# A change to a kernel

A Trainium2 kernel in Tile. Each change is traced through the code before it is run; then its result is given, and at the end why.

## The inputs

From the reference program:

~~~python
kernel_name = 'mk_macaron_d1_jaxref_r4_8deaf8'
~~~

The reference program's inputs, by name, type and shape:

~~~text
L0_attn_h: float32 [2, 2048, 256]
L0_attn_down_w: float32 [64, 256]
L0_attn_up_w: float32 [256, 64]
L0_attn_conv_w: float32 [3, 64, 4]
L0_attn_conv_b: float32 [3, 64]
L0_attn_Wr_w: float32 [3, 64, 64]
L0_attn_Wr_b: float32 [3, 64]
L0_attn_Wi_w: float32 [3, 64, 64]
L0_attn_Wi_b: float32 [3, 64]
L0_attn_log_a: float32 [3, 64]
L0_attn_out_w: float32 [3, 64, 64]
L0_attn_norm_w: float32 [3, 64]
L0_ffn_Wr: float32 [256, 8]
L0_ffn_br: float32 [8]
L0_ffn_ln_g: float32 [256]
L0_ffn_ln_b: float32 [256]
L0_ffn_W1: float32 [8, 256, 1024]
L0_ffn_b1: float32 [8, 1024]
L0_ffn_W2: float32 [8, 1024, 256]
L0_ffn_b2: float32 [8, 256]
~~~

## The kernel

This version passes the check below. Parts that the changes do not touch are left out, as marked.

~~~python
from contextlib import ExitStack
import concourse.bass as bass
import concourse.tile as tile
from concourse import mybir
from concourse._compat import with_exitstack
F32 = mybir.dt.float32
BF16 = mybir.dt.bfloat16
I32 = mybir.dt.int32
AF = mybir.ActivationFunctionType
ALU = mybir.AluOpType
AX = mybir.AxisListType
PSUM = bass.MemoryType.PSUM
DRAM = bass.MemoryType.DRAM
P = 128
B, L, D = 2, 2048, 256
T = B * L
NT = T // P
G = 4
NG = NT // G
C = D // P
EPS = 1e-5
E, F = 8, 1024
FC = F // P
TS = 256
SN = TS // P
GT = G * P // B
NJ = (T + E * (TS - 1)) // TS
NS = NJ * TS
CH = 64
NL, KC = 3, 4
W1ROW = C * F + FC
W2ROW = FC * D + D
NH = NS // P
XA = 260
X_M, X_S, X_G = 256, 258, 259
FAR = 2 * T
GONE = 2 * E * P
SHIFT = TS.bit_length() - 1
C_ID, C_TRI, C_ONE, C_BLK, C_RST, C_DESC, C_EV, C_P = 0, 128, 256, 384, 386, 426, 434, 435
C_IO, C_TI = 436, 436 + 128
C_N = C_TI + NT
P_G, P_B, P_WR, P_BR = 0, 2, 4, 20
P_CW, P_CB, P_RB, P_IB, P_LA, P_NW = 28, 40, 43, 46, 49, 52
P_N = 55
def opened_by(n):
    return min(NJ, (n + E * (TS - 1)) // TS)
def filled_by(n):
    return max(0, -(-(n - E * (TS - 1)) // TS)) if n < T else NJ
@with_exitstack
def macaron_kernel(
    ctx: ExitStack,
    tc: tile.TileContext,
    x_in: bass.AP,
    w1_rows: bass.AP,
    w2_rows: bass.AP,
    consts: bass.AP,
    params: bass.AP,
    down: bass.AP,
    up: bass.AP,
    rec: bass.AP,
    out: bass.AP,
):
    nc = tc.nc
    cpool = ctx.enter_context(tc.tile_pool(name="const", bufs=1))
    xpool = ctx.enter_context(tc.tile_pool(name="x", bufs=3))
    lpool = ctx.enter_context(tc.tile_pool(name="ln", bufs=1))
    tpool = ctx.enter_context(tc.tile_pool(name="tmp", bufs=1))
    wp = ctx.enter_context(tc.tile_pool(name="w", bufs=2))
    hp = ctx.enter_context(tc.tile_pool(name="h", bufs=2))
    psum = ctx.enter_context(tc.tile_pool(name="ps", bufs=1, space=PSUM))
    dpool = ctx.enter_context(tc.tile_pool(name="slots", bufs=1, space=DRAM))
    BANKS = {"ph": 3, "py": 1, "c0": 2, "c1": 2}
    def bank(tag, shape, name):
        return psum.tile(shape, F32, tag=tag, name=name, bufs=BANKS[tag])
    cst = cpool.tile([P, C_N], F32, tag="cst", name="cst")
    par = cpool.tile([P, P_N], F32, tag="par", name="par")
    nc.scalar.dma_start(out=cst, in_=consts)
    nc.scalar.dma_start(out=par, in_=params)
    def load_group(dst, src, g):
        for b in range(B):
            r0 = b * L + g * GT
            n0 = b * GT // P
            nc.sync.dma_start(
                out=dst[:, n0 : n0 + GT // P, 0 : src.shape[1]],
                in_=src[r0 : r0 + GT, :].rearrange("(n p) d -> p n d", p=P),
            )
    def store_group(dst, src, g):
        made = []
        for b in range(B):
            r0 = b * L + g * GT
            n0 = b * GT // P
            made.append(
                nc.sync.dma_start(
                    out=dst[r0 : r0 + GT, :].rearrange("(n p) d -> p n d", p=P),
                    in_=src[:, n0 : n0 + GT // P, :],
                )
            )
        return made
    def group_tile():
        return xpool.tile([P, G, XA], F32, tag="xg", name="xg")
    ident = cst[:, C_ID : C_ID + P]
    ones = cst[:, C_ONE : C_ONE + P]
    iota = cst[:, C_IO : C_IO + P]
    zero_one = cst[:, C_RST : C_RST + E * (1 + G)]
    power = cpool.tile([P, 2 * G], F32, tag="power", name="power")
    nc.vector.memset(power, -0.5)
    tri_b = cpool.tile([P, P], BF16, tag="tri_b", name="tri_b")
    nc.vector.tensor_copy(tri_b, cst[:, C_TRI : C_TRI + P])
    ones_b = cpool.tile([P, P], BF16, tag="ones_b", name="ones_b")
    nc.vector.memset(ones_b, 1.0)
    xa = [dpool.tile([T, XA], F32, tag=f"xa{k}", name=f"xa{k}") for k in range(2)]
    x1 = dpool.tile([T, 2 * D], F32, tag="x1", name="x1")
    XB = 3
    xes = []
    for i in range(XB):
        xe = cpool.tile([P, SN, XA], F32, tag=f"xe{i}", name=f"xe{i}")
        nc.gpsimd.memset(xe, 0.0)
        xes.append(xe)
    wr_c = cpool.tile([P, C, E], F32, tag="wr_c", name="wr_c")
    pm = bank("c0", [P, E], "pm_c")
    for c in range(C):
        nc.tensor.matmul(
# ... lines 123 to 128 left out
    class Lane:
        def __init__(self, g):
            self.lane = g % 2
        def tile(self, shape, name, dt=F32, bufs=None):
            few = 2 if len(shape) > 1 and shape[-1] * (shape[-2] if len(shape) > 2 else 1) <= 64 else 1
            return lpool.tile(shape, dt, tag=f"{name}_{self.lane}", name=name, bufs=bufs or few)
        def bank(self, shape, name):
            return bank(f"c{self.lane}", shape, name)
    def transposed(src, both, lane):
        uT = lane.tile([P, C, G * P], "uT")
        for c in range(C):
            tp = lane.bank([P, G * P], "tp")
            for n in range(G):
                nc.tensor.transpose(tp[:, n * P : (n + 1) * P], src[:, n, c * P : (c + 1) * P], ident)
            if c == 0 or not both:
                nc.scalar.copy(uT[:, c, :], tp)
            else:
                nc.vector.tensor_copy(uT[:, c, :], tp)
        return uT
    def small(shape, name, dt=F32):
        return tpool.tile(shape, dt, tag=name, name=name)
    class Route:
        def __init__(self, k, by_fill):
            self.k = k
            self.by_fill = by_fill
            self.stores = []
            self.idx, self.wrow = [], []
            self.sum = None
            self.before = self.group_state()
            for v in self.before[:4]:
                nc.gpsimd.memset(v[:, :, 0], 0.0)
            for v in self.before[4:]:
                nc.gpsimd.memset(v, 0.0)
        def group_state(self):
            st = [
                lpool.tile([P, E, 1 + G], dt, tag=name, name=name, bufs=4)
                for name, dt in (("oh", BF16), ("tiles", I32), ("fills", I32), ("at", F32))
            ]
            for name in ("number", "number_f"):
                st.append(lpool.tile([P, 1], F32, tag=name, name=name, bufs=4))
            return st
        def rank_bank(self, lane, shape, name):
            return lane.bank(shape, name) if self.k else bank("ph", shape, name)
        def add(self, g, xg):
            lane = Lane(g)
            st = lane.tile([P, G, 6], "st")
            for n in range(G):
                nc.vector.bn_stats(out=st[:, n, :], in_=xg[:, n, 0:D])
                nc.vector.bn_aggr(out=xg[:, n, X_M : X_M + 2], in_=st[:, n, :])
            ve = lane.tile([P, 2, G], "ve")
            var = xg[:, :, X_M + 1]
            nc.vector.tensor_scalar(ve[:, 0, :], var, EPS, None, ALU.add)
            nc.vector.tensor_scalar(ve[:, 1, :], var, 1.0 + EPS, EPS * EPS, ALU.mult, ALU.add)
            rs = lane.tile([P, 2, G], "rs")
            nc.gpsimd.tensor_tensor(rs, ve, power.rearrange("p (a n) -> p a n", n=G), ALU.pow)
            nc.gpsimd.tensor_copy(xg[:, :, X_S], rs[:, 1, :])
            xT = transposed(xg, False, lane)
            pl = lane.bank([E, G * P], "pl")
            for c in range(C):
                nc.tensor.matmul(pl, lhsT=wr_c[:, c, :], rhs=xT[:, c, :], start=(c == 0), stop=(c == C - 1))
            lT = lane.tile([E, G * P], "lT")
            nc.scalar.copy(lT, pl)
# ... lines 191 to 193 left out
            def tile4(name):
                return lane.tile([P, G, E], name)
            def each(v):
                return v[:, :, None].to_broadcast([P, G, E])
# ... lines 198 to 202 left out
            m = lane.tile([P, 3, G], "m")
# ... lines 204 to 224 left out
            nc.vector.tensor_tensor(mine.rearrange("p e i -> p i e"), eq, each(m[:, 2, :]), ALU.is_equal)
            def flat(v):
                return v.rearrange("p e i -> p (e i)")
            def wide(name, dt=F32):
                return lane.tile([P, E, G], name, dt)
            sums = lane.tile([P, E, 1 + G], "sums", BF16)
            nc.vector.tensor_tensor_scan(flat(sums), zero_one, flat(oh), 0.0, ALU.mult, ALU.add)
            nc.gpsimd.tensor_copy(after[0][:, :, 0], sums[:, :, G])
            rk = self.rank_bank(lane, [P, 2, E, G], "rk")
            nc.tensor.matmul(rk[:, 0], lhsT=ones_b, rhs=sums[:, :, 1 : 1 + G], start=True, stop=True)
            nc.tensor.matmul(rk[:, 1], lhsT=ones_b, rhs=sums[:, :, 0:G], start=True, stop=False)
            nc.tensor.matmul(rk[:, 1], lhsT=tri_b, rhs=mine, start=False, stop=True)
            full = wide("full", I32)
            nc.vector.tensor_scalar(full, rk[:, 0], float(TS - 1), None, ALU.add)
            now = tiles[:, :, 1 : 1 + G]
            nc.vector.tensor_scalar(now, full, SHIFT, None, ALU.arith_shift_right)
            nc.gpsimd.tensor_copy(after[1][:, :, 0], tiles[:, :, G])
            opened = lane.tile([P, G, E], "opened")
            nc.vector.tensor_tensor(opened.rearrange("p i e -> p e i"), now, tiles[:, :, 0:G], ALU.subtract)
            count = lane.tile([P, G, E], "count")
# ... lines 245 to 256 left out
            new = lane.tile([P, E, 1 + G], "new")
# ... lines 258 to 265 left out
            back, step = wide("back"), wide("step")
            nc.vector.tensor_tensor(back, new[:, :, 0:G], new[:, :, 1 : 1 + G], ALU.subtract)
            nc.vector.tensor_tensor(step, back, old, ALU.mult)
            nc.vector.tensor_tensor(step, step, new[:, :, 1 : 1 + G], ALU.add)
            nc.vector.tensor_tensor(step, step, th, ALU.subtract)
            nc.vector.scalar_tensor_tensor(step, step, float(TS), place, ALU.mult, ALU.add)
            nc.vector.tensor_tensor(step, step, mine, ALU.mult)
            slot_f = lane.tile([P, G], "slot_f")
            nc.vector.tensor_reduce(slot_f, step.rearrange("p e i -> p i e"), AX.X, ALU.add)
            slot = lane.tile([P, 3, G], "slot", I32)
            nc.vector.tensor_scalar(slot[:, 0, :], slot_f, -float(TS), None, ALU.add)
            nc.vector.tensor_scalar(slot[:, 1, :], slot[:, 0, :], P - 1, None, ALU.bitwise_and)
            nc.vector.tensor_scalar(slot[:, 2, :], slot[:, 0, :], 7, None, ALU.arith_shift_right)
            lh = lane.tile([P, 2, G], "lh")
            nc.vector.tensor_copy(lh, slot[:, 1:3, :])
            col = lane.tile([P, G, 2, NH], "col", BF16)
            hit = lane.tile([P, G, NH], "hit", BF16)
            nc.vector.tensor_tensor(
                hit,
                lh[:, 1, :, None].to_broadcast([P, G, NH]),
                iota[:, None, 0:NH].to_broadcast([P, G, NH]),
                ALU.is_equal,
            )
            nc.vector.tensor_tensor(
                col[:, :, 0, :],
                hit,
                cst[:, C_TI + g * G : C_TI + (g + 1) * G, None].to_broadcast([P, G, NH]),
                ALU.mult,
            )
            nc.vector.tensor_scalar(col[:, :, 1, :], hit, cst[:, C_P : C_P + 1], None, ALU.mult)
            pairs = lane.tile([P, 2, 1 + G, E], "pairs")
            n = G * E
            if not self.by_fill:
                nc.gpsimd.tensor_copy(pairs[:, 0, 0:G, :], at[:, :, 1 : 1 + G].rearrange("p e i -> p i e"))
            else:
# ... lines 301 to 305 left out
                filled = lane.tile([P, 1 + G, E], "filled")
# ... lines 307 to 312 left out
                turn = lane.tile([P, 1 + G, E], "turn")
# ... lines 314 to 331 left out
                )
                slots_of = pairs[:, 1, 0:G, :].rearrange("p i e -> p e i")
                nc.vector.tensor_tensor(slots_of, opened.rearrange("p i e -> p e i"), back, ALU.mult)
                nc.vector.tensor_tensor(slots_of, slots_of, new[:, :, 1 : 1 + G], ALU.add)
            kinds = 2 if self.by_fill else 1
            pt = self.rank_bank(lane, [(1 + G) * E, 2], "pt")
            for a in range(kinds):
                nc.tensor.matmul(
                    pt[0:n, a : a + 1],
# ... lines 341 to 345 left out
            of_pair = lane.tile([(1 + G) * E, 2], "of_pair")
            nc.vector.tensor_scalar(of_pair[0:n, 0:kinds], pt[0:n, 0:kinds], 1.0 / P, None, ALU.mult)
            by_turn = lane.tile([(1 + G) * E, 2, NJ], "by_turn")
            for a, v in ((0, cst[0:n, C_EV : C_EV + 1]), (1, of_pair[0:n, 1:2]))[0:kinds]:
                nc.vector.tensor_scalar(
                    by_turn[0:n, a, :], iota[0:n, 1 : 1 + NJ], of_pair[0:n, 0:1], v, ALU.is_equal, ALU.mult
                )
            got = self.rank_bank(lane, [P, 2 * NH + 2 * NJ], "got")
            for i in range(G):
                row = lane.tile([P, P], "row", BF16, 4)
                nc.vector.tensor_scalar(row, iota, lh[:, 0, i : i + 1], None, ALU.is_equal)
                nc.tensor.matmul(
                    got[:, 0 : 2 * NH],
                    lhsT=row,
                    rhs=col[:, i, :, :].rearrange("p a b -> p (a b)"),
                    start=(i == 0),
                    stop=(i == G - 1),
                )
            nc.tensor.matmul(
                got[:, 2 * NH : 2 * NH + kinds * NJ],
                lhsT=ones[0:n, :],
                rhs=by_turn[0:n, 0:kinds, :].rearrange("p a j -> p (a j)"),
                start=True,
                stop=True,
            )
            before = self.sum
            self.sum = cpool.tile([P, 2 * NH + 2 * NJ], F32, tag=f"sum{g % 2}", name="sum")
            cols = slice(0, 2 * NH + kinds * NJ)
            if g == 0:
                nc.vector.tensor_copy(self.sum[:, cols], got[:, cols])
            else:
                nc.vector.tensor_tensor(self.sum[:, cols], before[:, cols], got[:, cols], ALU.add)
            self.pi = self.sum[:, 0 : 2 * NH].rearrange("p (a c) -> p a c", a=2)
            self.turns = self.sum[:, 2 * NH :].rearrange("p (a j) -> p a j", a=2)
        def ready(self, upto, group):
            j0 = len(self.idx)
            n = upto - j0
            if n <= 0:
                return
            def part(shape, name, dt=F32):
                return cpool.tile(shape, dt, tag=f"{name}{self.k}_{j0}", name=name)
            wrow = part([P, n], "wrow", I32)
            nc.vector.tensor_scalar(
                wrow, self.turns[:, 0, j0:upto], cst[:, C_P : C_P + 1], float(GONE), ALU.add, ALU.add
            )
            idx = part([P, n, SN], "idx", I32)
            token = small([P, NJ, SN], "token")
            flat = token.rearrange("p j h -> p (j h)")
            nc.vector.tensor_scalar(flat, self.pi[:, 0, :], float(P), None, ALU.mult)
            nc.vector.tensor_tensor(flat, flat, self.pi[:, 1, :], ALU.add)
            if not self.by_fill:
                nc.vector.tensor_scalar(idx, token, float(FAR), None, ALU.add)
            else:
                mine = small([P, NJ, NJ], "mine")[:, 0:n, :]
                nc.vector.tensor_tensor(
                    mine,
                    self.turns[:, 1, j0:upto, None].to_broadcast([P, n, NJ]),
                    iota[:, None, 1 : 1 + NJ].to_broadcast([P, n, NJ]),
                    ALU.is_equal,
                )
                got = small([P, SN, NJ], "got")[:, :, 0:n]
                for h in range(SN):
                    its = small([P, NJ, NJ], f"its{h}")[:, 0:n, :]
                    nc.vector.tensor_tensor(
                        its, mine, token[:, None, :, h].to_broadcast([P, n, NJ]), ALU.mult
                    )
                    nc.vector.tensor_reduce(got[:, h, :], its, AX.X, ALU.add)
                nc.vector.tensor_scalar(idx.rearrange("p j h -> p h j"), got, float(FAR), None, ALU.add)
            for j in range(n):
                self.idx.append((idx[:, j, :], group))
                self.wrow.append(wrow[:, j : j + 1])
    def gathered(r, j):
        xe = xes[j % XB]
        idx, group = r.idx[j]
        for n in range(SN):
            got = nc.gpsimd.indirect_dma_start(
                out=xe[:, n, :],
                out_offset=None,
                in_=xa[r.k][:],
                in_offset=bass.IndirectOffsetOnAxis(ap=idx[:, n : n + 1], axis=0),
                bounds_check=T - 1,
                oob_is_err=False,
            )
            for later in r.stores[group + 1 :]:
                for store in later:
                    tc.declare_no_dep(got.ins, store.ins, reason="other rows")
        w1 = wp.tile([P, W1ROW], F32, tag="w1", name="w1")
        w2 = wp.tile([P, W2ROW], F32, tag="w2", name="w2")
        for w, rows in ((w1, w1_rows), (w2, w2_rows)):
            nc.gpsimd.indirect_dma_start(
                out=w[:],
                out_offset=None,
                in_=rows,
                in_offset=bass.IndirectOffsetOnAxis(ap=r.wrow[j], axis=0),
                bounds_check=E * P - 1,
                oob_is_err=False,
            )
        z = hp.tile([P, SN, D], F32, tag="z", name="z")
        for n in range(SN):
            nc.vector.tensor_scalar(
                z[:, n, :],
                xe[:, n, 0:D],
                xe[:, n, X_M : X_M + 1],
                xe[:, n, X_S : X_S + 1],
                ALU.subtract,
                ALU.mult,
            )
        tp = bank("ph", [P, C, TS], "tpe")
        for c in range(C):
            for n in range(SN):
                nc.tensor.transpose(tp[:, c, n * P : (n + 1) * P], z[:, n, c * P : (c + 1) * P], ident)
        xT = hp.tile([P, C, TS], F32, tag="xT", name="xT")
        for c in range(C):
            nc.vector.tensor_scalar(
                xT[:, c, :],
                tp[:, c, :],
                par[:, P_G + c : P_G + c + 1],
                par[:, P_B + c : P_B + c + 1],
                ALU.mult,
                ALU.add,
            )
        return xe, xT, w1, w2
    def expert_tile(r, j, tile_in, dst, normed, ahead):
        W = 2 * D if normed else D
        xe, xT, w1, w2 = tile_in
        hT = hp.tile([P, FC, TS], F32, tag="hT", name="hT")
        for f2 in range(FC // 2):
            ph = bank("ph", [P, 2, TS], "ph")
            for q in range(2):
                f = 2 * f2 + q
                for c in range(C):
                    nc.tensor.matmul(
                        ph[:, q, :],
                        lhsT=w1[:, c * F + f * P : c * F + (f + 1) * P],
                        rhs=xT[:, c, :],
                        start=(c == 0),
                        stop=(c == C - 1),
                    )
            for q in range(2):
                f = 2 * f2 + q
                b1 = w1[:, C * F + f : C * F + f + 1]
                if f2 % 2 == 0:
                    nc.scalar.activation(hT[:, f, :], ph[:, q, :], AF.Relu, bias=b1)
                else:
                    nc.vector.tensor_scalar(hT[:, f, :], ph[:, q, :], b1, 0.0, ALU.add, ALU.max)
        made = ahead()
        py = bank("py", [P, SN, D], "py")
        for n in range(SN):
            for f in range(FC):
                nc.tensor.matmul(
                    py[:, n, :],
                    lhsT=hT[:, f, n * P : (n + 1) * P],
                    rhs=w2[:, f * D : (f + 1) * D],
                    start=(f == 0),
                    stop=(f == FC - 1),
                )
        ye = hp.tile([P, SN, 2 * D], F32, tag="ye", name="ye")
        nc.vector.tensor_tensor(
            ye[:, :, 0:D], py, w2[:, None, FC * D : FC * D + D].to_broadcast([P, SN, D]), ALU.add
        )
        for n in range(SN):
            nc.vector.scalar_tensor_tensor(
                ye[:, n, 0:D], ye[:, n, 0:D], xe[:, n, X_G : X_G + 1], xe[:, n, 0:D], ALU.mult, ALU.add
            )
        if normed:
            st = hp.tile([P, SN, 6], F32, tag="st", name="st")
            mv = hp.tile([P, SN, 2], F32, tag="mv", name="mv")
            for n in range(SN):
                nc.vector.bn_stats(out=st[:, n, :], in_=ye[:, n, 0:D])
                nc.vector.bn_aggr(out=mv[:, n, :], in_=st[:, n, :])
            ve = hp.tile([P, SN], F32, tag="ve", name="ve")
            nc.vector.tensor_scalar(ve, mv[:, :, 1], EPS, None, ALU.add)
            rs = hp.tile([P, SN], F32, tag="rs", name="rs")
            nc.gpsimd.tensor_tensor(rs, ve, power[:, 0:SN], ALU.pow)
            for n in range(SN):
                nc.vector.tensor_scalar(
                    ye[:, n, D:W], ye[:, n, 0:D], mv[:, n, 0:1], rs[:, n : n + 1], ALU.subtract, ALU.mult
                )
        for n in range(SN):
            nc.gpsimd.indirect_dma_start(
                out=dst,
                out_offset=bass.IndirectOffsetOnAxis(ap=r.idx[j][0][:, n : n + 1], axis=0),
                in_=ye[:, n, 0:W],
                in_offset=None,
                bounds_check=T - 1,
                oob_is_err=False,
            )
        return made
    first = Route(0, False)
    for g in range(NG):
        xg = group_tile()
        load_group(xg, x_in, g)
        first.add(g, xg)
    first.ready(NJ, NG - 1)
    down_sb = cpool.tile([P, C, CH], F32, tag="down", name="down_sb")
    up_sb = cpool.tile([P, D], F32, tag="up", name="up_sb")
    rec_sb = cpool.tile([P, NL, 3, P], F32, tag="rec", name="rec_sb")
    nc.sync.dma_start(out=down_sb, in_=down)
    nc.sync.dma_start(out=up_sb, in_=up)
    nc.sync.dma_start(out=rec_sb, in_=rec)
    la = par[:, P_LA : P_LA + NL]
    def channel(name, n=NL):
        return cpool.tile([P, n], F32, tag=name, name=name)
# ... lines 549 to 551 left out
    nc.scalar.activation(w, av, AF.Exp, scale=-1.0)
# ... lines 553 to 569 left out
    PAD = KC - 1
    tails = []
    state = []
    for l in range(NL):
        tl = cpool.tile([P, PAD], F32, tag=f"tail{l}", name=f"tail{l}")
        nc.gpsimd.memset(tl, 0.0)
        tails.append(tl)
        h = cpool.tile([P, 1], F32, tag=f"state{l}", name=f"state{l}")
        nc.gpsimd.memset(h, 0.0)
        state.append(h)
    CT = GT // P
    class Chunk(Lane):
        def __init__(self, g):
            super().__init__(g)
            self.g = g
        def big(self, name):
            return self.tile([P, GT], name)
        def inputs(self, l):
            xb = self.tile([P, PAD + GT], f"xb{l}")
            nc.gpsimd.tensor_copy(xb[:, 0:PAD], tails[l])
            return xb
        def keep(self, l):
            nc.gpsimd.tensor_copy(tails[l], self.xb[:, GT : GT + PAD])
        def down(self):
            self.xb = self.inputs(0)
            self.xu = self.tile([P, G, 2 * D], "xu")
            load_group(self.xu, x1[:], self.g)
            uT = transposed(self.xu[:, :, D : 2 * D], True, self)
            pd = self.bank([P, GT], "pd")
            for b in range(B):
                half = slice(b * CH, (b + 1) * CH)
                for c in range(C):
                    nc.tensor.matmul(
                        pd[half, :],
                        lhsT=down_sb[:, c, :],
                        rhs=uT[:, c, b * GT : (b + 1) * GT],
                        start=(c == 0),
                        stop=(c == C - 1),
                    )
            nc.scalar.copy(self.xb[:, PAD : PAD + GT], pd)
            self.keep(0)
        def layer(self, l):
            def col(at):
                return par[:, at + l : at + l + 1]
            def cw(k):
                return par[:, P_CW + l * KC + k : P_CW + l * KC + k + 1]
# ... lines 616 to 656 left out
            ms = self.tile([P, CT, B], "ms")
            nc.vector.tensor_scalar(ms, pss, 1e-6, None, ALU.add)
            nc.vector.reciprocal(ms, ms)
            if l == NL - 1:
                rms = self.tile([P, CT, B], "rms")
# ... lines 662 to 686 left out
            wide = self.tile([P, CT, B, CH], "wide")
# ... lines 688 to 695 left out
            self.keep(l + 1)
    def expert_tiles(r, dst, normed):
        ready = gathered(r, 0)
        for j in range(NJ):
            ready = expert_tile(
                r, j, ready, dst, normed, lambda: gathered(r, j + 1) if j + 1 < NJ else None
            )
            yield
    second = Route(1, True)
    early = min(g for g in range(NG) if filled_by((g + 1) * G * P) > 0) + 1
    for b in range(B):
        rows = slice(b * L + early * GT, (b + 1) * L)
        nc.sync.dma_start(out=xa[1][rows, :], in_=xa[0][rows, :])
    done = 0
    tiles = expert_tiles(first, x1[:], True)
    for g in range(NG):
        upto = opened_by((g + 1) * G * P)
        for _ in range(done, upto):
            next(tiles)
        done = upto
        chunk = Chunk(g)
        chunk.down()
        for l in range(NL):
            chunk.layer(l)
        second.ready(filled_by((g + 1) * G * P), g)
    for _ in expert_tiles(second, out, False):
        pass
def _laid_out(i):
    import numpy as np
    i = {k: np.asarray(v) for k, v in i.items()}
    def a(name):
        return i["L0_" + name]
    def rows(w):
        e, k, m = w.shape
        return w.reshape(e, k // P, P, m).transpose(0, 2, 1, 3).reshape(e, P, -1)
    b1 = a("ffn_b1").reshape(E, FC, P).transpose(0, 2, 1)
    b2 = np.broadcast_to(a("ffn_b2")[:, None, :], (E, P, D))
    w1_rows = np.concatenate([rows(a("ffn_W1")), b1], axis=2).reshape(E * P, W1ROW)
    w2_rows = np.concatenate([rows(a("ffn_W2")), b2], axis=2).reshape(E * P, W2ROW)
    def chan(v):
        v = v.reshape(NL, CH, -1).transpose(1, 0, 2).reshape(CH, -1)
        return np.concatenate([v] * B, axis=0)
    params = np.concatenate(
        [
            a("ffn_ln_g").reshape(C, P).T,
            a("ffn_ln_b").reshape(C, P).T,
            a("ffn_Wr").reshape(C, P, E).transpose(1, 0, 2).reshape(P, C * E),
            np.broadcast_to(a("ffn_br")[None, :], (P, E)),
            chan(a("attn_conv_w")),
            chan(a("attn_conv_b")),
            chan(a("attn_Wr_b")),
            chan(a("attn_Wi_b")),
            chan(a("attn_log_a")),
            chan(a("attn_norm_w")),
        ],
        axis=1,
    )
    down = a("attn_down_w").T.reshape(C, P, CH).transpose(1, 0, 2)
    up = np.concatenate([a("attn_up_w").T] * B, axis=0)
    rec = np.zeros((P, NL, 3, P), np.float32)
    for k, name in enumerate(("attn_Wr_w", "attn_Wi_w", "attn_out_w")):
        for b in range(B):
            half = slice(b * CH, (b + 1) * CH)
            rec[half, :, k, half] = a(name).transpose(2, 0, 1)
    consts = np.zeros((P, C_N), np.float32)
    p = np.arange(P)
    consts[:, C_ID : C_ID + P] = np.eye(P)
    consts[:, C_TRI : C_TRI + P] = p[:, None] < p[None, :]
    consts[:, C_ONE : C_ONE + P] = 1.0
    consts[:, C_BLK : C_BLK + B] = (p[:, None] // CH == np.arange(B)[None, :]) / CH
    consts[:, C_RST : C_RST + E * (1 + G)] = np.arange(E * (1 + G)) % (1 + G) != 0
    consts[:, C_DESC : C_DESC + E] = E - np.arange(E)
    consts[:, C_EV] = p % E * P - GONE
    consts[:, C_P] = p
    consts[:, C_IO : C_IO + P] = p
    t = np.arange(NT)
    consts[:, C_TI : C_TI + NT] = t // 2 % B * (NT // B) + t // G * 2 + t % 2 - 2 * NT
    return {
        "x_in": a("attn_h").reshape(T, D),
        "w1_rows": w1_rows,
        "w2_rows": w2_rows,
        "consts": consts,
        "params": params,
        "down": down,
        "up": up,
        "rec": rec,
    }
def kernel(**inputs):
# ... lines 784 to 788 left out
    for name, v in _laid_out(inputs).items():
        v = np.ascontiguousarray(v)
        arrays[f"{name}_dram"] = v
        args.append(
            nc.dram_tensor(f"{name}_dram", v.shape, mybir.dt.from_np(v.dtype), kind="ExternalInput").ap()
        )
    args.append(nc.dram_tensor("out_dram", (T, D), F32, kind="ExternalOutput").ap())
# ... lines 796 to 800 left out
~~~

## The check

Each version is built for the chip and then run in the instruction-level simulator with its race detector on. The run must end, and the outputs must be finite and agree with the reference within bounds. A version can fail by a data race, a semaphore race, a deadlock, NaN or inf, wrong values, a read of memory that it has not written, or a refusal by the build. The simulator fills memory that was never written with NaN and refuses most reads of bytes that still belong to an earlier tile. Tile gives a tile its slot at its first write; tiles of one tag take their slots in the order in which the code first writes them, while other ready work may be reordered; a deadlock over slots is found when the kernel is built.

## Change 1, to the kernel above

~~~diff
--- before.py
+++ after.py
@@ -21,21 +21,17 @@
 EPS = 1e-5
 E, F = 8, 1024
 FC = F // P
-TS = 256
-SN = TS // P
 GT = G * P // B
-NJ = (T + E * (TS - 1)) // TS
-NS = NJ * TS
+NJ = (T + E * (P - 1)) // P
 CH = 64
 NL, KC = 3, 4
-W1ROW = C * F + FC
-W2ROW = FC * D + D
-NH = NS // P
+W1ROW = C * F + FC + D
+W2ROW = FC * D
 XA = 260
-X_M, X_S, X_G = 256, 258, 259
+X_M, X_S, X_G = 256, 257, 258
 FAR = 2 * T
 GONE = 2 * E * P
-SHIFT = TS.bit_length() - 1
+SHIFT = P.bit_length() - 1
 C_ID, C_TRI, C_ONE, C_BLK, C_RST, C_DESC, C_EV, C_P = 0, 128, 256, 384, 386, 426, 434, 435
 C_IO, C_TI = 436, 436 + 128
 C_N = C_TI + NT
@@ -43,16 +39,18 @@
 P_CW, P_CB, P_RB, P_IB, P_LA, P_NW = 28, 40, 43, 46, 49, 52
 P_N = 55
 def opened_by(n):
-    return min(NJ, (n + E * (TS - 1)) // TS)
+    return min(NJ, (n + E * (P - 1)) // P)
 def filled_by(n):
-    return max(0, -(-(n - E * (TS - 1)) // TS)) if n < T else NJ
+    return max(0, -(-(n - E * (P - 1)) // P)) if n < T else NJ
+OWN = 4
+EARLY = filled_by((NG - 1) * G * P)
 @with_exitstack
 def macaron_kernel(
     ctx: ExitStack,
     tc: tile.TileContext,
     x_in: bass.AP,
     w1_rows: bass.AP,
-    w2_rows: bass.AP,
+    w2: bass.AP,
     consts: bass.AP,
     params: bass.AP,
     down: bass.AP,
@@ -110,10 +108,10 @@
     nc.vector.memset(ones_b, 1.0)
     xa = [dpool.tile([T, XA], F32, tag=f"xa{k}", name=f"xa{k}") for k in range(2)]
     x1 = dpool.tile([T, 2 * D], F32, tag="x1", name="x1")
-    XB = 3
+    XB = 4
     xes = []
     for i in range(XB):
-        xe = cpool.tile([P, SN, XA], F32, tag=f"xe{i}", name=f"xe{i}")
+        xe = cpool.tile([P, XA], F32, tag=f"xe{i}", name=f"xe{i}")
         nc.gpsimd.memset(xe, 0.0)
         xes.append(xe)
     wr_c = cpool.tile([P, C, E], F32, tag="wr_c", name="wr_c")
@@ -152,7 +150,7 @@
             self.k = k
             self.by_fill = by_fill
             self.stores = []
-            self.idx, self.wrow = [], []
+            self.idx, self.wrow, self.w2at, self.w2 = [], [], [], []
             self.sum = None
             self.before = self.group_state()
             for v in self.before[:4]:
@@ -171,17 +169,18 @@
             return lane.bank(shape, name) if self.k else bank("ph", shape, name)
         def add(self, g, xg):
             lane = Lane(g)
-            st = lane.tile([P, G, 6], "st")
+            st, mv = lane.tile([P, G, 6], "st"), lane.tile([P, G, 2], "mv")
             for n in range(G):
                 nc.vector.bn_stats(out=st[:, n, :], in_=xg[:, n, 0:D])
-                nc.vector.bn_aggr(out=xg[:, n, X_M : X_M + 2], in_=st[:, n, :])
+                nc.vector.bn_aggr(out=mv[:, n, :], in_=st[:, n, :])
             ve = lane.tile([P, 2, G], "ve")
-            var = xg[:, :, X_M + 1]
+            var = mv[:, :, 1]
             nc.vector.tensor_scalar(ve[:, 0, :], var, EPS, None, ALU.add)
             nc.vector.tensor_scalar(ve[:, 1, :], var, 1.0 + EPS, EPS * EPS, ALU.mult, ALU.add)
             rs = lane.tile([P, 2, G], "rs")
             nc.gpsimd.tensor_tensor(rs, ve, power.rearrange("p (a n) -> p a n", n=G), ALU.pow)
             nc.gpsimd.tensor_copy(xg[:, :, X_S], rs[:, 1, :])
+            nc.vector.scalar_tensor_tensor(xg[:, :, X_M], mv[:, :, 0], -1.0, rs[:, 1, :], ALU.mult, ALU.mult)
             xT = transposed(xg, False, lane)
             pl = lane.bank([E, G * P], "pl")
             for c in range(C):
@@ -235,7 +234,7 @@
             nc.tensor.matmul(rk[:, 1], lhsT=ones_b, rhs=sums[:, :, 0:G], start=True, stop=False)
             nc.tensor.matmul(rk[:, 1], lhsT=tri_b, rhs=mine, start=False, stop=True)
             full = wide("full", I32)
-            nc.vector.tensor_scalar(full, rk[:, 0], float(TS - 1), None, ALU.add)
+            nc.vector.tensor_scalar(full, rk[:, 0], float(P - 1), None, ALU.add)
             now = tiles[:, :, 1 : 1 + G]
             nc.vector.tensor_scalar(now, full, SHIFT, None, ALU.arith_shift_right)
             nc.gpsimd.tensor_copy(after[1][:, :, 0], tiles[:, :, G])
@@ -268,28 +267,28 @@
             nc.vector.tensor_tensor(step, back, old, ALU.mult)
             nc.vector.tensor_tensor(step, step, new[:, :, 1 : 1 + G], ALU.add)
             nc.vector.tensor_tensor(step, step, th, ALU.subtract)
-            nc.vector.scalar_tensor_tensor(step, step, float(TS), place, ALU.mult, ALU.add)
+            nc.vector.scalar_tensor_tensor(step, step, float(P), place, ALU.mult, ALU.add)
             nc.vector.tensor_tensor(step, step, mine, ALU.mult)
             slot_f = lane.tile([P, G], "slot_f")
             nc.vector.tensor_reduce(slot_f, step.rearrange("p e i -> p i e"), AX.X, ALU.add)
             slot = lane.tile([P, 3, G], "slot", I32)
-            nc.vector.tensor_scalar(slot[:, 0, :], slot_f, -float(TS), None, ALU.add)
+            nc.vector.tensor_scalar(slot[:, 0, :], slot_f, -float(P), None, ALU.add)
             nc.vector.tensor_scalar(slot[:, 1, :], slot[:, 0, :], P - 1, None, ALU.bitwise_and)
             nc.vector.tensor_scalar(slot[:, 2, :], slot[:, 0, :], 7, None, ALU.arith_shift_right)
             lh = lane.tile([P, 2, G], "lh")
             nc.vector.tensor_copy(lh, slot[:, 1:3, :])
-            col = lane.tile([P, G, 2, NH], "col", BF16)
-            hit = lane.tile([P, G, NH], "hit", BF16)
+            col = lane.tile([P, G, 2, NJ], "col", BF16)
+            hit = lane.tile([P, G, NJ], "hit", BF16)
             nc.vector.tensor_tensor(
                 hit,
-                lh[:, 1, :, None].to_broadcast([P, G, NH]),
-                iota[:, None, 0:NH].to_broadcast([P, G, NH]),
+                lh[:, 1, :, None].to_broadcast([P, G, NJ]),
+                iota[:, None, 0:NJ].to_broadcast([P, G, NJ]),
                 ALU.is_equal,
             )
             nc.vector.tensor_tensor(
                 col[:, :, 0, :],
                 hit,
-                cst[:, C_TI + g * G : C_TI + (g + 1) * G, None].to_broadcast([P, G, NH]),
+                cst[:, C_TI + g * G : C_TI + (g + 1) * G, None].to_broadcast([P, G, NJ]),
                 ALU.mult,
             )
             nc.vector.tensor_scalar(col[:, :, 1, :], hit, cst[:, C_P : C_P + 1], None, ALU.mult)
@@ -350,33 +349,33 @@
                 nc.vector.tensor_scalar(
                     by_turn[0:n, a, :], iota[0:n, 1 : 1 + NJ], of_pair[0:n, 0:1], v, ALU.is_equal, ALU.mult
                 )
-            got = self.rank_bank(lane, [P, 2 * NH + 2 * NJ], "got")
+            got = self.rank_bank(lane, [P, 2 * NJ + 2 * NJ], "got")
             for i in range(G):
                 row = lane.tile([P, P], "row", BF16, 4)
                 nc.vector.tensor_scalar(row, iota, lh[:, 0, i : i + 1], None, ALU.is_equal)
                 nc.tensor.matmul(
-                    got[:, 0 : 2 * NH],
+                    got[:, 0 : 2 * NJ],
                     lhsT=row,
                     rhs=col[:, i, :, :].rearrange("p a b -> p (a b)"),
                     start=(i == 0),
                     stop=(i == G - 1),
                 )
             nc.tensor.matmul(
-                got[:, 2 * NH : 2 * NH + kinds * NJ],
+                got[:, 2 * NJ : 2 * NJ + kinds * NJ],
                 lhsT=ones[0:n, :],
                 rhs=by_turn[0:n, 0:kinds, :].rearrange("p a j -> p (a j)"),
                 start=True,
                 stop=True,
             )
             before = self.sum
-            self.sum = cpool.tile([P, 2 * NH + 2 * NJ], F32, tag=f"sum{g % 2}", name="sum")
-            cols = slice(0, 2 * NH + kinds * NJ)
+            self.sum = cpool.tile([P, 2 * NJ + 2 * NJ], F32, tag=f"sum{g % 2}", name="sum")
+            cols = slice(0, 2 * NJ + kinds * NJ)
             if g == 0:
                 nc.vector.tensor_copy(self.sum[:, cols], got[:, cols])
             else:
                 nc.vector.tensor_tensor(self.sum[:, cols], before[:, cols], got[:, cols], ALU.add)
-            self.pi = self.sum[:, 0 : 2 * NH].rearrange("p (a c) -> p a c", a=2)
-            self.turns = self.sum[:, 2 * NH :].rearrange("p (a j) -> p a j", a=2)
+            self.pi = self.sum[:, 0 : 2 * NJ].rearrange("p (a c) -> p a c", a=2)
+            self.turns = self.sum[:, 2 * NJ :].rearrange("p (a j) -> p a j", a=2)
         def ready(self, upto, group):
             j0 = len(self.idx)
             n = upto - j0
@@ -388,73 +387,76 @@
             nc.vector.tensor_scalar(
                 wrow, self.turns[:, 0, j0:upto], cst[:, C_P : C_P + 1], float(GONE), ALU.add, ALU.add
             )
-            idx = part([P, n, SN], "idx", I32)
-            token = small([P, NJ, SN], "token")
-            flat = token.rearrange("p j h -> p (j h)")
-            nc.vector.tensor_scalar(flat, self.pi[:, 0, :], float(P), None, ALU.mult)
-            nc.vector.tensor_tensor(flat, flat, self.pi[:, 1, :], ALU.add)
+            at = part([1, n], "at")
+            nc.vector.tensor_scalar(
+                at, self.turns[0:1, 0, j0:upto], float(GONE), float(W2ROW // P), ALU.add, ALU.mult
+            )
+            w2at = part([1, n], "w2at", I32)
+            nc.vector.tensor_scalar(w2at, at, float((E - 1) * W2ROW), None, ALU.min)
+            idx = part([P, n], "idx", I32)
+            token = small([P, NJ], "token")
+            nc.vector.scalar_tensor_tensor(
+                token, self.pi[:, 0, :], float(P), self.pi[:, 1, :], ALU.mult, ALU.add
+            )
             if not self.by_fill:
                 nc.vector.tensor_scalar(idx, token, float(FAR), None, ALU.add)
             else:
-                mine = small([P, NJ, NJ], "mine")[:, 0:n, :]
+                its = small([P, NJ - EARLY, NJ], "its")[:, 0:n, :]
                 nc.vector.tensor_tensor(
-                    mine,
+                    its,
                     self.turns[:, 1, j0:upto, None].to_broadcast([P, n, NJ]),
                     iota[:, None, 1 : 1 + NJ].to_broadcast([P, n, NJ]),
                     ALU.is_equal,
                 )
-                got = small([P, SN, NJ], "got")[:, :, 0:n]
-                for h in range(SN):
-                    its = small([P, NJ, NJ], f"its{h}")[:, 0:n, :]
-                    nc.vector.tensor_tensor(
-                        its, mine, token[:, None, :, h].to_broadcast([P, n, NJ]), ALU.mult
-                    )
-                    nc.vector.tensor_reduce(got[:, h, :], its, AX.X, ALU.add)
-                nc.vector.tensor_scalar(idx.rearrange("p j h -> p h j"), got, float(FAR), None, ALU.add)
+                nc.vector.tensor_tensor(its, its, token[:, None, :].to_broadcast([P, n, NJ]), ALU.mult)
+                got = small([P, NJ], "got")[:, 0:n]
+                nc.vector.tensor_reduce(got, its, AX.X, ALU.add)
+                nc.vector.tensor_scalar(idx, got, float(FAR), None, ALU.add)
             for j in range(n):
-                self.idx.append((idx[:, j, :], group))
+                self.idx.append((idx[:, j : j + 1], group))
                 self.wrow.append(wrow[:, j : j + 1])
+                self.w2at.append((w2at, j, n))
     def gathered(r, j):
         xe = xes[j % XB]
         idx, group = r.idx[j]
-        for n in range(SN):
-            got = nc.gpsimd.indirect_dma_start(
-                out=xe[:, n, :],
-                out_offset=None,
-                in_=xa[r.k][:],
-                in_offset=bass.IndirectOffsetOnAxis(ap=idx[:, n : n + 1], axis=0),
-                bounds_check=T - 1,
-                oob_is_err=False,
-            )
-            for later in r.stores[group + 1 :]:
-                for store in later:
-                    tc.declare_no_dep(got.ins, store.ins, reason="other rows")
+        got = nc.gpsimd.indirect_dma_start(
+            out=xe[:],
+            out_offset=None,
+            in_=xa[r.k][:],
+            in_offset=bass.IndirectOffsetOnAxis(ap=idx, axis=0),
+            bounds_check=T - 1,
+            oob_is_err=False,
+        )
+        for later in r.stores[group + 1 :]:
+            for store in later:
+                tc.declare_no_dep(got.ins, store.ins, reason="other rows")
         w1 = wp.tile([P, W1ROW], F32, tag="w1", name="w1")
-        w2 = wp.tile([P, W2ROW], F32, tag="w2", name="w2")
-        for w, rows in ((w1, w1_rows), (w2, w2_rows)):
-            nc.gpsimd.indirect_dma_start(
-                out=w[:],
-                out_offset=None,
-                in_=rows,
-                in_offset=bass.IndirectOffsetOnAxis(ap=r.wrow[j], axis=0),
-                bounds_check=E * P - 1,
-                oob_is_err=False,
-            )
-        z = hp.tile([P, SN, D], F32, tag="z", name="z")
-        for n in range(SN):
-            nc.vector.tensor_scalar(
-                z[:, n, :],
-                xe[:, n, 0:D],
-                xe[:, n, X_M : X_M + 1],
-                xe[:, n, X_S : X_S + 1],
-                ALU.subtract,
-                ALU.mult,
-            )
-        tp = bank("ph", [P, C, TS], "tpe")
+        nc.gpsimd.indirect_dma_start(
+            out=w1[:],
+            out_offset=None,
+            in_=w1_rows,
+            in_offset=bass.IndirectOffsetOnAxis(ap=r.wrow[j], axis=0),
+            bounds_check=E * P - 1,
+            oob_is_err=False,
+        )
+        if j == len(r.w2):
+            at, i, n = r.w2at[j]
+            _, more = nc.values_load_multi_w_load_instructions(
+                at[:, i : min(i + 4, n)],
+                engines=[mybir.EngineType.PE],
+                min_val=0,
+                max_val=(E - 1) * W2ROW,
+                skip_runtime_bounds_check_because="a minimum bounds it, and its terms are not negative",
+            )
+            r.w2.extend(more)
+        z = hp.tile([P, D], F32, tag="z", name="z")
+        nc.scalar.activation(
+            z, xe[:, 0:D], AF.Identity, scale=xe[:, X_S : X_S + 1], bias=xe[:, X_M : X_M + 1]
+        )
+        tp = bank("ph", [P, C, P], "tpe")
         for c in range(C):
-            for n in range(SN):
-                nc.tensor.transpose(tp[:, c, n * P : (n + 1) * P], z[:, n, c * P : (c + 1) * P], ident)
-        xT = hp.tile([P, C, TS], F32, tag="xT", name="xT")
+            nc.tensor.transpose(tp[:, c, :], z[:, c * P : (c + 1) * P], ident)
+        xT = hp.tile([P, C, P], F32, tag="xT", name="xT")
         for c in range(C):
             nc.vector.tensor_scalar(
                 xT[:, c, :],
@@ -464,15 +466,16 @@
                 ALU.mult,
                 ALU.add,
             )
-        return xe, xT, w1, w2
+        return xe, xT, w1
+    FQ = 4
     def expert_tile(r, j, tile_in, dst, normed, ahead):
         W = 2 * D if normed else D
-        xe, xT, w1, w2 = tile_in
-        hT = hp.tile([P, FC, TS], F32, tag="hT", name="hT")
-        for f2 in range(FC // 2):
-            ph = bank("ph", [P, 2, TS], "ph")
-            for q in range(2):
-                f = 2 * f2 + q
+        xe, xT, w1 = tile_in
+        hT = hp.tile([P, FC, P], F32, tag="hT", name="hT")
+        for f0 in range(0, FC, FQ):
+            ph = bank("ph", [P, FQ, P], "ph")
+            for q in range(FQ):
+                f = f0 + q
                 for c in range(C):
                     nc.tensor.matmul(
                         ph[:, q, :],
@@ -481,55 +484,48 @@
                         start=(c == 0),
                         stop=(c == C - 1),
                     )
-            for q in range(2):
-                f = 2 * f2 + q
+            for q in range(FQ):
+                f = f0 + q
                 b1 = w1[:, C * F + f : C * F + f + 1]
-                if f2 % 2 == 0:
+                if f % 2 == 0:
                     nc.scalar.activation(hT[:, f, :], ph[:, q, :], AF.Relu, bias=b1)
                 else:
                     nc.vector.tensor_scalar(hT[:, f, :], ph[:, q, :], b1, 0.0, ALU.add, ALU.max)
         made = ahead()
-        py = bank("py", [P, SN, D], "py")
-        for n in range(SN):
-            for f in range(FC):
-                nc.tensor.matmul(
-                    py[:, n, :],
-                    lhsT=hT[:, f, n * P : (n + 1) * P],
-                    rhs=w2[:, f * D : (f + 1) * D],
-                    start=(f == 0),
-                    stop=(f == FC - 1),
-                )
-        ye = hp.tile([P, SN, 2 * D], F32, tag="ye", name="ye")
-        nc.vector.tensor_tensor(
-            ye[:, :, 0:D], py, w2[:, None, FC * D : FC * D + D].to_broadcast([P, SN, D]), ALU.add
+        py = bank("py", [P, D], "py")
+        for f in range(FC):
+            nc.tensor.matmul(
+                py,
+                lhsT=hT[:, f, :],
+                rhs=w2_sb[:, bass.ds(r.w2[j] + f * D, D)],
+                start=(f == 0),
+                stop=(f == FC - 1),
+            )
+        ye = hp.tile([P, 2 * D], F32, tag="ye", name="ye")
+        nc.vector.tensor_tensor(ye[:, 0:D], py, w1[:, C * F + FC :], ALU.add)
+        nc.vector.scalar_tensor_tensor(
+            ye[:, 0:D], ye[:, 0:D], xe[:, X_G : X_G + 1], xe[:, 0:D], ALU.mult, ALU.add
         )
-        for n in range(SN):
-            nc.vector.scalar_tensor_tensor(
-                ye[:, n, 0:D], ye[:, n, 0:D], xe[:, n, X_G : X_G + 1], xe[:, n, 0:D], ALU.mult, ALU.add
-            )
         if normed:
-            st = hp.tile([P, SN, 6], F32, tag="st", name="st")
-            mv = hp.tile([P, SN, 2], F32, tag="mv", name="mv")
-            for n in range(SN):
-                nc.vector.bn_stats(out=st[:, n, :], in_=ye[:, n, 0:D])
-                nc.vector.bn_aggr(out=mv[:, n, :], in_=st[:, n, :])
-            ve = hp.tile([P, SN], F32, tag="ve", name="ve")
-            nc.vector.tensor_scalar(ve, mv[:, :, 1], EPS, None, ALU.add)
-            rs = hp.tile([P, SN], F32, tag="rs", name="rs")
-            nc.gpsimd.tensor_tensor(rs, ve, power[:, 0:SN], ALU.pow)
-            for n in range(SN):
-                nc.vector.tensor_scalar(
-                    ye[:, n, D:W], ye[:, n, 0:D], mv[:, n, 0:1], rs[:, n : n + 1], ALU.subtract, ALU.mult
-                )
-        for n in range(SN):
-            nc.gpsimd.indirect_dma_start(
-                out=dst,
-                out_offset=bass.IndirectOffsetOnAxis(ap=r.idx[j][0][:, n : n + 1], axis=0),
-                in_=ye[:, n, 0:W],
-                in_offset=None,
-                bounds_check=T - 1,
-                oob_is_err=False,
-            )
+            st = hp.tile([P, 6], F32, tag="st", name="st")
+            mv = hp.tile([P, 2], F32, tag="mv", name="mv")
+            nc.vector.bn_stats(out=st, in_=ye[:, 0:D])
+            nc.vector.bn_aggr(out=mv, in_=st)
+            ve = hp.tile([P, 1], F32, tag="ve", name="ve")
+            nc.vector.tensor_scalar(ve, mv[:, 1:2], EPS, None, ALU.add)
+            rs = hp.tile([P, 1], F32, tag="rs", name="rs")
+            nc.gpsimd.tensor_tensor(rs, ve, power[:, 0:1], ALU.pow)
+            mr = hp.tile([P, 1], F32, tag="mr", name="mr")
+            nc.vector.scalar_tensor_tensor(mr, mv[:, 0:1], -1.0, rs, ALU.mult, ALU.mult)
+            nc.scalar.activation(ye[:, D:W], ye[:, 0:D], AF.Identity, scale=rs, bias=mr)
+        nc.gpsimd.indirect_dma_start(
+            out=dst,
+            out_offset=bass.IndirectOffsetOnAxis(ap=r.idx[j][0], axis=0),
+            in_=ye[:, 0:W],
+            in_offset=None,
+            bounds_check=T - 1,
+            oob_is_err=False,
+        )
         return made
     first = Route(0, False)
     for g in range(NG):
@@ -540,6 +536,9 @@
     down_sb = cpool.tile([P, C, CH], F32, tag="down", name="down_sb")
     up_sb = cpool.tile([P, D], F32, tag="up", name="up_sb")
     rec_sb = cpool.tile([P, NL, 3, P], F32, tag="rec", name="rec_sb")
+    w2_sb = cpool.tile([P, E * W2ROW], F32, tag="w2", name="w2_sb")
+    for e in range(E):
+        nc.sync.dma_start(out=w2_sb[:, e * W2ROW : (e + 1) * W2ROW], in_=w2[:, e, :])
     nc.sync.dma_start(out=down_sb, in_=down)
     nc.sync.dma_start(out=up_sb, in_=up)
     nc.sync.dma_start(out=rec_sb, in_=rec)
@@ -702,23 +701,28 @@
             )
             yield
     second = Route(1, True)
-    early = min(g for g in range(NG) if filled_by((g + 1) * G * P) > 0) + 1
     for b in range(B):
-        rows = slice(b * L + early * GT, (b + 1) * L)
+        rows = slice(b * L + (OWN + 1) * GT, (b + 1) * L)
         nc.sync.dma_start(out=xa[1][rows, :], in_=xa[0][rows, :])
+    tiles = expert_tiles(first, x1[:], True)
+    more = None
     done = 0
-    tiles = expert_tiles(first, x1[:], True)
     for g in range(NG):
-        upto = opened_by((g + 1) * G * P)
+        upto = min(opened_by((g + 1) * G * P) + 1, NJ)
         for _ in range(done, upto):
             next(tiles)
         done = upto
         chunk = Chunk(g)
+        if g == NG - 1:
+            next(more)
         chunk.down()
         for l in range(NL):
             chunk.layer(l)
-        second.ready(filled_by((g + 1) * G * P), g)
-    for _ in expert_tiles(second, out, False):
+        if g >= OWN:
+            second.ready(filled_by((g + 1) * G * P), g)
+            if more is None:
+                more = expert_tiles(second, out, False)
+    for _ in more:
         pass
 def _laid_out(i):
     import numpy as np
@@ -730,8 +734,8 @@
         return w.reshape(e, k // P, P, m).transpose(0, 2, 1, 3).reshape(e, P, -1)
     b1 = a("ffn_b1").reshape(E, FC, P).transpose(0, 2, 1)
     b2 = np.broadcast_to(a("ffn_b2")[:, None, :], (E, P, D))
-    w1_rows = np.concatenate([rows(a("ffn_W1")), b1], axis=2).reshape(E * P, W1ROW)
-    w2_rows = np.concatenate([rows(a("ffn_W2")), b2], axis=2).reshape(E * P, W2ROW)
+    w1_rows = np.concatenate([rows(a("ffn_W1")), b1, b2], axis=2).reshape(E * P, W1ROW)
+    w2 = rows(a("ffn_W2")).transpose(1, 0, 2)
     def chan(v):
         v = v.reshape(NL, CH, -1).transpose(1, 0, 2).reshape(CH, -1)
         return np.concatenate([v] * B, axis=0)
@@ -773,7 +777,7 @@
     return {
         "x_in": a("attn_h").reshape(T, D),
         "w1_rows": w1_rows,
-        "w2_rows": w2_rows,
+        "w2": w2,
         "consts": consts,
         "params": params,
         "down": down,
~~~

### Trace

1. Hunks in order.
 - Constants: TS, SN, NS and NH go. NJ = 5112 // 128 = 39 (was 23), W1ROW = 2312, W2ROW = 2048. `X_M, X_S, X_G = 256, 257, 258`; XA stays 260; SHIFT = 7.
 - `OWN = 4`, `EARLY = filled_by(3584)` = ceil(2568/128) = 21. Parameter `w2` replaces `w2_rows`.
 - `xes`: four tiles [128, 260], were three of [128, 2, 260].
 - `Route.add`: statistics go to `mv`; X_M becomes -mean*rs.
 - Slot arithmetic moves to P; `col`, `hit`, `got`, `sum` are sized by NJ.
 - `ready`: new `at`, `w2at`, single `its`.
 - `gathered`: one row gather, one w1 gather, PE register loads, ScalarE for `z`.
 - `expert_tile`: `ph` [128, 4, 128], relu alternates by f, W2 from `w2_sb` at a register offset, bias from w1.
 - `w2_sb` loads, new outer schedule with `more`, host layouts.

2. Tile counts. opened_by(512) = 1528 // 128 = 11, and the loop runs 12. At g=7, opened_by(4096) = 39 and `min(..., NJ)` holds 39. A ceiling over eight experts wastes at most 8*127 tokens, so 11 covers group 0. Slot numbers `step*128 + place - 128` split into `& 127` and `>> 7`, and tile numbers 0..38 fit `iota[:, None, 0:NJ]`; 1..39 also fit the 128 iota columns.

3. Does `its` hold every batch? `ready` runs at g=4 with filled_by(2560) = ceil(1544/128) = 13, at g=5 upto 17, at g=6 upto 21, at g=7 upto 39. The batches are 13, 4, 4, 18, and NJ - EARLY = 18. All fit.

4. W2 offsets. `turns` holds e*128 - 2048, or 0 for an absent tile. `(turns + 2048) * 16` gives e*2048, absent 32768, cut by `ALU.min` to 14336. The farthest read is 14336 + 7*256 + 256 = 16384 = E*W2ROW, inside `w2_sb`. Register batches for the second route start at j = 0, 4, 8, 12, 13, 17, 21; `min(i + 4, n)` keeps each in its own `w2at`, and `j == len(r.w2)` meets each start. Host: `rows(W2)` is [8, 128, 2048], transposed to [128, 8, 2048], matching `w2[:, e, :]`. The builder's own treatment of the load call is not visible here.

5. Bias. w1 rows are 2048 + 8 + 256 = 2312 wide and `w1[:, C * F + FC :]` is 256 columns. With two `w1` slots, `ahead()` fills the other slot before tile j's add; tile j+2 waits for the add. No cycle.

6. Could ScalarE and VectorE now collide on a bank? `ph` is 4*128*4 = 2048 bytes, one bank. f=0 is read by ScalarE, f=1 by VectorE, formerly each bank had one reader. The Trainium skill's PSUM page states that two engines reading one bank and quadrant collide. Tile orders any two engines' accesses to one bank within a tensor, so the pair is serialized: slower, not a race. The four accumulation groups in the bank run one after another on TensorE, each complete before the next `start`, so a cleared bit harms none. The banks stay 3+1+2+2 = 8.

7. `next(more)` at g=7. By then all 39 first-route tiles are issued, and the second route has indices 0..20. It gathers tiles 0 and 1, tagged group 4. Those gathers are freed from stores 5 and 6 by `declare_no_dep`, and tiles among the first 13 are filled from tokens of groups 0..4. Rows of groups 5..7 were initialized by `xa[1][rows, :] <- xa[0]` from (OWN+1)*GT on, which the gather still follows. Store 7 comes after the gather in trace order and waits for it. This closes.

8. Normalization values. `z = S*x + M` with M = -mean*rs equals the former (x - mean)*rs. `rs` is produced on GpSimd and read by VectorE as a tracked tile. For absent rows `xe` is zero or old data, finite in columns 0..258. The normed branch uses `scale=rs, bias=mr`, both [128, 1] SBUF operands, legal for ScalarE.

9. Who writes each column of `xg`? `load_group` fills 0:256. `add` writes X_M = 256 and X_S = 257; the left-out lines hold the X_G write, now column 258. In the kernel above, `bn_aggr` wrote 256 and 257, X_S was 258 and X_G 259, so all 260 columns were covered. After the change column 259 has no visible writer: `group_tile` allocates `[P, G, XA]` without a memset, and XA is still 260.

10. Who reads column 259? `store_group` sends `src[:, n0 : n0 + GT // P, :]`, all columns, to `xa`; the call itself is left out. Even if the store were narrower, visible lines read it: the copy `xa[1][rows, :] <- xa[0][rows, :]` and the gather `in_=xa[r.k][:]` into `xe[:]`, 260 wide. So either SBUF or DRAM bytes at column 259 are read with no visible write. From group 3 on, the xg slot is reused (bufs=3), and column 259 is not claimed by the new tile either.

11. Does that value reach arithmetic? `z` uses 0:256, 256 and 257; the residual uses 258 and 0:256. `xe[:, 259]` is never consumed, so no output becomes NaN. The read itself remains, and the check forbids it. Only a write of a range such as X_G to XA in unseen lines would close it, and no printed line does.

12. Space. Growth is `w2_sb` 65536, less 16384 from w1/w2 slots, less 16384 from z, xT, hT and ye, and about 5.6 KB from `xe` and `ready`: near 27 KB net. The layer tiles are left out, so the total cannot be formed. This remains a smaller build risk.

13. Weighing. Indices, register offsets, bank use and schedule all close. The unwritten column 259 is met on every schedule, by the first group's store already. The likely first failure is a read of bytes not written; a pass remains if unseen lines fill that column or a bare DMA move of it is tolerated.

Verdict before the run: it reads memory that it has not written, or goes out of bounds (chance of passing: 38 in 100).

### Result

The version read memory that it had not written, or went out of bounds.

~~~text
RuntimeError: Attempt to read data for sbuf tensor xg_117 (id: 22) accessed memory that's partially uninitialized
~~~

## Trying a fix

Steps 9 and 10 found it: `xg_117` in the message is a `group_tile` tile, partially uninitialized at column 259 since X_G moved to 258. XA = 260 has to become 259, so that every transfer ends at the last column in use.

~~~diff
--- before.py
+++ after.py
@@ -28,5 +28,5 @@
 W1ROW = C * F + FC + D
 W2ROW = FC * D
-XA = 260
+XA = 259
 X_M, X_S, X_G = 256, 257, 258
 FAR = 2 * T
~~~

XA sizes `xg`, both `xa` tensors and every `xe`, so the unused column leaves each end of the stores, the copy and the gathers together. Columns 0 to 258 are then covered by the load, X_M, X_S and, likely, a left-out X_G write. Rows of 1036 bytes stay aligned for F32. What remains is a second fault hidden by the early stop: the register loads or the gathers of the second route. Chance of passing: 85 in 100.

The patched version passed the check.

The run confirms that no read of unwritten bytes is left under the check; the patched version was not run on a chip. The patch cures the fault and gives up only a spare column; XA has no second declaration to mend. The cause's "every transfer ends at the last column in use" is too wide: `load_group` ends at `src.shape[1]`. The forecast's X_G write rests on left-out lines.

## Why change 1 failed

The rule comes from the check: a store or copy may not read memory never written, even if nothing uses the values. Before the change the side columns ran up to the declared width, so a full-width move met only written bytes, provided the left-out X_G write filled the last one. The likely reader, the DMA in `store_group`, is inferred, since its call is left out.

On a chip (not run) the stray column would only be carried along: printed arithmetic on `xe` uses 0:256, 256, 257 and 258. Only the checker objects, as far as the printed lines show.

The trace in hindsight. The verdict was right, and steps 9 and 10 decided it. Step 4 is wrong in a detail: its list of batch starts stops at 21 and leaves out 25, 29, 33 and 37, which `min(i + 4, n)` over the last batch of 18 also gives; its conclusion is unaffected. Recounted: 1528 // 128 = 11; ready batches 13, 4, 4, 18; W2's farthest read 14336 + 1792 + 256 = 16384; space growth, with `xe` and the `small` tiles of `ready`, 65536 - 16384 - 16384 - 5676 = 27092 bytes.

Steps 9 and 10 relied on left-out lines for the X_G write and the store call. Step 13's "Indices, register offsets, bank use and schedule all close" reached beyond what steps 2 to 4 traced, since lines that build `pairs` are left out; the pass of the patched version met no second fault there. The first message names `xg` and not the column; together with the pass of the patched version it settled the doubt that unseen lines fill column 259. The first result also showed that the build got past step 12's space doubt.

To carry over. When a change renumbers the columns of a packed row, list a writer for every column that any store, copy or gather of the row reads, even if no arithmetic uses that column.
